# A change to a kernel

A Trainium2 kernel in raw Bass. Each change is traced through the code before it is run; then its result is given, and at the end why.

## The inputs

The reference program's inputs, by name, type and shape:

~~~text
x: float32 [32, 256, 128]
adj: float32 [32, 256, 256]
L0_gnn_w_se: float32 [3, 128]
L0_gnn_b_se: float32 [3]
L0_gnn_conv1_w: float32 [128, 128, 1]
L0_gnn_bn1_g: float32 [128]
L0_gnn_bn1_b: float32 [128]
L0_gnn_bn1_m: float32 [128]
L0_gnn_bn1_v: float32 [128]
L0_gnn_conv2_w: float32 [128, 128, 17]
L0_gnn_bn2_g: float32 [128]
L0_gnn_bn2_b: float32 [128]
L0_gnn_bn2_m: float32 [128]
L0_gnn_bn2_v: float32 [128]
L0_gnn_w_msg: float32 [128, 128]
L0_gnn_b_msg: float32 [128]
L0_gnn_w_ih: float32 [384, 256]
L0_gnn_b_ih: float32 [384]
L0_gnn_w_hh: float32 [384, 128]
L0_gnn_b_hh: float32 [384]
~~~

## The kernel

This version passes the check below. Parts that the changes do not touch are left out, as marked.

~~~python
from contextlib import ExitStack
import numpy as np
import concourse.bass as bass
from concourse import mybir
ALU = mybir.AluOpType
ACT = mybir.ActivationFunctionType
F32 = mybir.dt.float32
F32R = mybir.dt.float32r
P = 128
B = 32
N = 256
TAPS = 17
# ... lines 13 to 16 left out
C = GB * N
# ... lines 18 to 20 left out
JP = PAD // PH
CH = 512
NC = C // CH
MB = N // P
NB = CH // P
TG = TAPS // 4
SL = GB * J
QS = SL // NC
RUN = QS - 4 * JP
KIND = 16
# ... lines 31 to 38 stand in the diff
PRODUCTS = [
    (H3, S0123, True), (D2, S02, True), (D3, S13, False),
    (E1, S01, True), (F0, 0, True), (E3, S23, False),
    (F1, 1, False), (F2, 2, False), (F3, 3, False),
]
NP = len(PRODUCTS)
# ... lines 45 to 57 left out
def build(nc, xt_d, xn_d, adj_d, first_d, wsm_d, wcv_d, idn_d, bmsg_d, out_d):
    with ExitStack() as ctx:
        def sb(name, shape, dt=F32):
            return ctx.enter_context(nc.sbuf_tensor(name, shape, dt))
        def sem(name):
            return ctx.enter_context(nc.semaphore(name))
        x = sb("x", [P, C])
        xr = sb("xr", [P, 4, CH])
        xs, r = xr[:, 0:2, :], xr[:, 2:4, :]
        x_hi, x_lo = sb("x_hi", [P, C], F32R), sb("x_lo", [P, C], F32R)
# ... lines 68 to 74 stand in the diff
        cw_hi = sb("cw_hi", [P, TAPS + NSUM * TG, P], F32R)
        cw_lo = sb("cw_lo", [P, TAPS + NSUM * TG, P], F32R)
        w_hl = sb("w_hl", [P, 2, NW, P], F32R)
        w_hi, w_lo = w_hl[:, 0], w_hl[:, 1]
        first = sb("first", [P, P + MW + NPAR])
        w_first, wm, cst = first[:, 0:P], first[:, P:P + MW], first[:, P + MW:]
        idn = sb("idn", [P, P])
        vec = sb("vec", [P, NVEC])
        bias_rows = sb("bias_rows", [P, MW])
        idn4 = bias_rows[:, 0:P]
        S = sb("S", [P, Q, MB, 4, 4])
        sq3, sq, sqn = sb("sq3", [P, MB * 4, 3]), sb("sq", [P, MB * 4, 1]), sb("sqn", [P, MB * 4, 1])
# ... lines 87 to 96 stand in the diff
        mv = first[:, 96:P].rearrange("p (n s) -> p n s", s=2)
        rstd = mv[:, :, 1]
        shift = mv[:, :, 0].rearrange("p (n s) -> p n s", s=NB)
# ... lines 100 to 105 stand in the diff
        taps = xn
        tapsum = [x[:, i * CH:(i + 1) * CH].rearrange("p (g o) -> p g o", g=TG) for i in range(4)]
# ... lines 108 to 110 left out
        bmsg = z[0:2, 1, P:P + MW]
        w_hhr = z[:, 1, CH - P:CH]
        bank = [ctx.enter_context(nc.psum_tensor(f"bank{i}", [P, CH], F32)) for i in range(8)]
        conv1_bank = bank[0]
        msg_bank = [bank[1], bank[7]]
        lr_bank = [bank[6], bank[5]]
        turn_bank = [bank[6], bank[6], bank[6], bank[1]]
        turn_final_bank = [bank[0], bank[0], bank[1], bank[7]]
        r_bank, z_bank, in_bank, hn_bank = bank[2], bank[3], bank[4], bank[5]
        dist_bank = bank[2:6]
        z_final_bank = [bank[3], bank[2]]
        nmp_bank = bank[1]
        shared_bank, side_bank = bank[6], [bank[7], bank[0]]
# ... lines 124 to 144 left out
        nmp_done, mhi_ready, m_ready = sem("nmp_done"), sem("mhi_ready"), sem("m_ready")
        d_ready, vahi_ready, va_ready = sem("d_ready"), sem("vahi_ready"), sem("va_ready")
        h3hi_ready, h3_ready = sem("h3hi_ready"), sem("h3_ready")
        bn1_ready, idn_loaded, hhr_ready = sem("bn1_ready"), sem("idn_loaded"), sem("hhr_ready")
        elow_ready, ehigh_ready = sem("elow_ready"), sem("ehigh_ready")
# ... lines 150 to 156 stand in the diff
        bias_spread, bias_kept, bias_set = sem("bias_spread"), sem("bias_kept"), sem("bias_set")
        e_ready, ef_ready, vbhi_ready, vb_ready = sem("e_ready"), sem("ef_ready"), sem("vbhi_ready"), sem("vb_ready")
        slot_diff, slot_hi, slot_lo = sem("slot_diff"), sem("slot_hi"), sem("slot_lo")
        conv2_done, copy_ready, p_ready = sem("conv2_done"), sem("copy_ready"), sem("p_ready")
# ... lines 161 to 170 left out
        def chunk(t, k):
            return t[:, k * CH:(k + 1) * CH]
        def nodes(t, b, mb):
            return t[:, b * N + mb * P:b * N + (mb + 1) * P]
        def both_blocks(bank):
            return bank[:, 0:MB * MW].rearrange("p (m c) -> p m c", m=MB)
        def part(t, s, k):
            return t[:, s, k * QS:(k + 1) * QS]
        def early(t, s, n, k):
            return t[:, k * CH + s * QS:k * CH + (s + n) * QS].rearrange("p (s m) -> p s m", s=n)
        def late(t, s, k):
            return t[:, s - F0, k * QS:(k + 1) * QS]
# ... lines 183 to 194 stand in the diff
            return t.rearrange("p (h m b) -> p m h b", h=2, b=2)
# ... lines 196 to 202 stand in the diff
            return H[:, c, :].rearrange("p (k m) -> p k m", k=NC)[:, :, 2 * JP:2 * JP + RUN]
        def grid(t):
            return t.rearrange("p (k m) -> p k m", k=NC)
        def odd_e(k):
            return EF[:, k % 2, 0:4, :].rearrange("p (a two) (m h b) -> p a two m h b", two=2, h=2, b=2)[:, :, 1]
        def odd_nodes(k):
            return odd_e(k)[:, :, :, 1]
        def halved(k):
            return EF[:, k % 2, 0:4, :].rearrange("p (a two) j -> p a two j", two=2)[:, :, 0, :]
        def f32(ap):
            return ap.bitcast(F32)
        @block.sync
        def _(sp):
            def load_x(g, k):
                sp.dma_start(chunk(x, k), xt_d[g, :, k * CH:(k + 1) * CH]).then_inc(x_loaded[k], 16)
            def load_xs(g, k):
                sp.dma_start(xs[:, k % 2], xt_d[g, :, k * CH:(k + 1) * CH]).then_inc(xs_loaded[k % 2], 16)
# ... lines 220 to 222 left out
            def load_adj(g, pair):
                sp.dma_start(adj[:, pair % 2], adj_d[g, pair]).then_inc(adj_loaded[pair % 2], 16)
# ... lines 225 to 228 left out
            def store_last(g):
                def rows(a, b):
                    return out_d[g, :, a:b, :], xn[:, a:b, :]
                sp.wait_ge(out_ready, 4 * g + 1)
                sp.dma_start(*rows(0, NB)).then_inc(out_stored[0], 16)
                for k in (1, 2):
                    sp.wait_ge(act_out_ready, k)
                    sp.dma_start(*rows(NB * k, NB * k + NB)).then_inc(out_stored[k], 16)
                k = NC - 1
                sp.wait_ge(out_ready, 4 * g + 2)
                sp.dma_start(*rows(NB * k, NB * k + 2)).then_inc(out_stored[k], 16)
                sp.wait_ge(out_ready, 4 * g + 3)
                sp.dma_start(*rows(NB * k + 2, NB * k + NB)).then_inc(out_stored[k], 16)
            def load_adj_late(g, pair):
                sp.wait_ge(a_ready, 8 * g + 2 * pair - 2)
# ... lines 244 to 298 left out
        def _(pe):
            def mm(out, lhs, rhs, start=False, stop=False):
                return nc.tensor.matmul(out, lhs, rhs, start=start, stop=stop, skip_group_check=True)
            def three(out, w_h, w_l, v_h, v_l, start, stop):
                mm(out, w_h, v_h, start=start)
                mm(out, w_h, v_l)
                return mm(out, w_l, v_h, stop=stop)
# ... lines 306 to 314 left out
            def spread(bank, cols, start):
                rows = bmsg_r[:, :].rearrange("p (o d) -> p o d", o=1).broadcast_to([P, cols // MW, MW])
                return mm(bank[:, 0:cols].rearrange("p (m c) -> p m c", c=MW), ones_r[:, :], rows, start=start)
            def messages(g, b, first=False):
# ... lines 319 to 324 left out
                bank, k = msg_first_bank[b] if first else msg_bank[b % 2], b // 2
# ... lines 326 to 329 left out
                for mb in range(MB):
                    own = src.rearrange("p (n b) -> p b n", b=2)[:, b % 2, mb * P:(mb + 1) * P]
                    last = mm(out[:, mb], own, wm[:, :], stop=(mb == MB - 1))
                last.then_inc(msg_done, 1)
            def keep_bias():
                pe.wait_ge(msg_ready, 5)
                spread(msg_first_bank[4], MW, True).then_inc(bias_spread, 1)
# ... lines 337 to 346 left out
            def distances(g, q, first=False):
# ... lines 348 to 353 left out
                for mb in range(MB):
                    for i in range(4):
                        rows = slice(32 * i, 32 * i + KIND)
# ... lines 357 to 360 left out
            def gather(g, b, first):
                pair = b // 2
# ... lines 363 to 368 left out
                elif b % 2 == 0:
                    pe.wait_ge(m_ready, 4 * g + pair)
                for mb in range(MB):
                    last = mm(nmp_bank[:, :].rearrange("p (n b) -> p b n", b=2)[:, b % 2], msg[:, b, mb, :],
# ... lines 373 to 382 stand in the diff
                for wh, wl, s in taps:
                    at = HQ * (i >= NTE) + 2 * s
                    vh, vl = (t[:, i, :, at:at + RUN // 2] for t in (T_hi, T_lo))
                    last = three(bank, wh, wl, vh, vl, s == 0, False)
                last.then_inc(third_done, 1)
            def halves(n, extra, bank):
                slot, f = PRODUCTS[n][0:2]
                i = THIRD[slot]
                out = bank[:, :].rearrange("p (x h b) -> p h x b", h=2, b=2)
                for t in range(TG + extra):
                    w = TAPS - 1 if t == TG else (4 * t + f if f < 4 else TAPS + TG * (f - 4) + t)
                    m = t // 2
                    at = (2 * (t % 2) if i >= NTE else 1 + t % 2) * HQ + 2 * m
                    vh, vl = (v[:, i, :, at:at + RUN // 2].rearrange("p k (m b) -> p k m b", b=2) for v in (T_hi, T_lo))
                    last = three(out[:, t % 2].rearrange("p (k m) b -> p k m b", k=NC), cw_hi[:, w, :], cw_lo[:, w, :],
                                 vh, vl, False, t == TG + extra - 1)
                last.then_inc(conv2_done, 1)
            def conv2(g, n, first):
                slot, f, extra = PRODUCTS[n]
                if n == 0:
                    pe.wait_ge(h3_ready, 4 * g + 4)
                elif n == 1:
# ... lines 405 to 407 left out
                elif n == 3:
                    pe.wait_ge(vb_ready, 4 * g)
                if first:
                    pe.wait_ge(cw_ready, n + 1)
# ... lines 412 to 428 stand in the diff
                elif n in SIDES:
                    out = side_bank[SIDES.index(n)]
                else:
                    out = side_bank[PHASES.index(n) % 2]
                for t in range(TG + extra):
                    w = 4 * t if t == TG else (4 * t + f if f < 4 else TAPS + TG * (f - 4) + t)
                    if slot in THIRD:
                        vh, vl = (v[:, THIRD[slot], :, 2 * t:2 * t + RUN] for v in (T_hi, T_lo))
                    else:
                        vh, vl = (whole(v, slot, QS)[:, :, 2 * t:2 * t + RUN]
                                  for v in ((ec_hi, ec_lo) if slot < NE else (V_hi, V_lo)))
                    last = three(out[:, :], cw_hi[:, w, :], cw_lo[:, w, :], vh, vl, n in SHARED and t == 0,
                                 t == TG + extra - 1)
                last.then_inc(conv2_done, 1)
# ... lines 443 to 467 left out
            def mix_stage(g, first):
                for n in (0, 1, 3, 2, 4, 5, 6, 7, 8) if first else range(NP):
# ... lines 470 to 472 left out
                    elif n == 0:
# ... lines 474 to 478 left out
                    elif n == 2:
                        pe.wait_ge(exp_ready, 8 * g + 4)
                        pe.wait_ge(vb_ready, 4 * g)
                        third(g, 0)
# ... lines 483 to 488 stand in the diff
                        if n == 4:
                            pe.wait_ge(pre_ready, 2 * g)
                            distances(g, 1)
                        gather(g, n - 2, first)
# ... lines 493 to 503 stand in the diff
                if k >= 1:
                    pe.wait_ge(r_ready, 4 * g + k)
                part(r_bank, HHR, xk, start=True)
                if k >= 1:
                    pe.wait_ge(hn_ready, 4 * g + k)
                part(hn_bank, HHN, xk, start=True, stop=True)
                if k >= 1:
                    pe.wait_ge(z_ready, 4 * g + k)
                part(z_bank, HHZ, xk, start=True).then_inc(gx_done, 1)
# ... lines 513 to 518 left out
                if k >= 1:
                    part(r_bank, ICR, ck, stop=True).then_inc(rhn_done, 1)
# ... lines 521 to 530 left out
                if k == 0:
                    pe.wait_ge(c_ready, 4 * g + 4)
                    part(r_bank, ICR, ck, stop=True).then_inc(rhn_done, 1)
                part(in_bank, ICN, ck, stop=True).then_inc(in_done, 1)
                if k == 0 and not last:
                    conv1(g + 1, k)
                part(z_bank, ICZ, ck, stop=True).then_inc(z_done, 1)
            def turn(g, k, last):
# ... lines 539 to 541 left out
                elif k in (1, 2):
                    pe.wait_ge(y_ready, 4 * g + k)
                elif k == NC - 1 and not last:
                    pe.wait_ge(msg_ready, 8 * g + 15)
                for j in range(NB):
                    turned = nc.tensor.transpose(turn_bank[k][:, j * P:(j + 1) * P],
                                                 r[:, k % 2, j * P:(j + 1) * P], idn[:, :])
# ... lines 549 to 555 stand in the diff
                part(r_bank, HHR, xk, start=True)
                part(r_bank, IMR, mk)
                pe.wait_ge(hn_ready, 4 * g + k)
                part(hn_bank, HHN, xk, start=True, stop=True)
                part(r_bank, ICR, ck, stop=True).then_inc(rhn_done, 1)
                turn(g, k - 1, True)
                pe.wait_ge(narg_ready, 4 * g + k)
                part(in_bank, IMN, mk, start=True)
                part(in_bank, ICN, ck, stop=True).then_inc(in_done, 1)
                pe.wait_ge(z_ready, 4 * g + k)
                pe.wait_ge(r_ready, 4 * g + k + 1)
# ... lines 567 to 573 stand in the diff
                k = NC - 1
                pe.wait_ge(idn4_ready, 1)
# ... lines 576 to 598 left out
            def warm(out, n, blocks):
                rows = ones_r[:, :].rearrange("p (o d) -> p o d", o=1).broadcast_to([P, blocks, P])
# ... lines 601 to 621 left out
        def _(act):
            def v(c):
                return vec[:, c:c + 1]
            def split_x(g, k, first):
# ... lines 626 to 632 left out
                nc.scalar.activation(chunk(x_hi, k), src, ACT.Copy).then_inc(xhi_ready, 1)
            def relu1(g, k, first=False):
                act.wait_ge(conv1_done, 4 * g + k + 1)
                src = (conv1_first_bank[k] if first else conv1_bank)[:, :].rearrange("p (c m) -> p c m", c=PH)
                dst = H[:, :, k * QS + 2 * JP:k * QS + 2 * JP + RUN]
                nc.scalar.activation(dst, src, ACT.Relu, bias=v(SH1), scale=v(SC1)).then_inc(h_ready, 1)
            def message(g, b, first=False):
# ... lines 640 to 642 left out
                nc.scalar.activation(S[:, b // 4, :, b % 4, :], out[:, :, P:MW], ACT.Copy).then_inc(msg_ready, 1)
            def set_bias(g, b):
# ... lines 645 to 648 left out
                rows = bias_rows[:, :].rearrange("p (o d) -> p o d", o=1).broadcast_to([P, MB, MW])
                nc.scalar.activation(both_blocks(msg_bank[b % 2]), rows, ACT.Copy).then_inc(bias_set, 1)
            def keep_bias():
                act.wait_ge(bias_spread, 1)
                nc.scalar.activation(bias_rows[:, :], msg_first_bank[4][:, 0:MW], ACT.Copy).then_inc(bias_kept, 1)
            def operands(g, q, first=False):
# ... lines 655 to 658 left out
                nc.scalar.activation(LR[:, :, :], src[:, :].rearrange("p (i n) -> p i n", i=2),
                                     ACT.Copy).then_inc(lr_ready, 1)
            def weights(g, b):
                act.wait_ge(dist_done, 8 * g + b + 1)
                if b >= 4:
                    act.wait_ge(nmp_done, 8 * g + b - 3)
# ... lines 665 to 673 stand in the diff
            def d_hi(g, k):
                act.wait_ge(d_ready, 4 * g + k + 1)
                nc.scalar.activation(early(ec_hi, D2, 2, k), EF[:, k % 2, 8:10, :],
                                     ACT.Copy).then_inc(vahi_ready, 1)
            def slot_high(slot, src, done, n):
                act.wait_ge(done, n)
                dst = T_hi[:, THIRD[slot], :, 0:QS] if slot in THIRD else whole(V_hi, slot, QS)
# ... lines 681 to 696 stand in the diff
                if j == 0 and side == 0 and not first:
                    act.wait_ge(msg_ready, 8 * g + 8)
                elif j == 1:
                    act.wait_ge(p_ready, 2 * g + side + 1)
                elif j == 2:
# ... lines 702 to 709 stand in the diff
            def half(g, side, first):
                act.wait_ge(conv2_done, NP * g + (4 if first and side == 1 else SIDES[side] + 1))
                nc.scalar.activation(P1[:, side, :], side_bank[side][:, :], ACT.Identity, bias=v(SH2),
                                     scale=v(SC2)).then_inc(p_ready, 1)
            def relu2(g, c):
                act.wait_ge(t_ready, 4 * g + c + 1)
                nc.scalar.activation(phase(c_hi, c), inner(c), ACT.Relu).then_inc(chi_ready, 1)
# ... lines 717 to 722 left out
            def mix_stage(g, first):
                if first:
                    slot_high(E1, E_all[:, 1], elow_ready, 1)
                    act.wait_ge(hhr_loaded, 16)
                    nc.scalar.activation(w_hi[:, 1, :], w_hhr, ACT.Copy).then_inc(whi_ready, 1)
# ... lines 728 to 734 left out
                    nc.scalar.activation(tw_hi[:, 0:2 * NTE, :], tapsum3, ACT.Copy).then_inc(twhi_ready, 1)
# ... lines 736 to 760 left out
                    shared(g, 2, 1)
# ... lines 762 to 771 left out
                    return
                shared(g, 0, 0)
# ... lines 774 to 790 stand in the diff
                normalise_rows(g - 1, 0)
                normalise_rows(g - 1, 1)
# ... lines 793 to 814 left out
            def gru_stage(g, last):
                for k in range(NC):
# ... lines 817 to 848 left out
                    if final:
                        for h in range(2):
                            half = slice(h * N, (h + 1) * N)
# ... lines 852 to 856 left out
            act.dma_start(xr[:, 0], xt_d[0, :, 0:CH]).then_inc(xs_loaded[0], 16)
            rest = xr[:, 1:4, :].rearrange("p k n -> p (k n)")
            act.dma_start(rest, xt_d[0, :, CH:]).then_inc(xs_loaded[1], 16)
            act.wait_ge(first_loaded, 16)
            nc.scalar.activation(w_hi[:, 0, :], w_first, ACT.Copy).then_inc(whi_ready, 1)
            sums = cw_hi[:, TAPS:, :].rearrange("p (s g) o -> p s g o", g=TG)
            def sum_hi(s):
                nc.scalar.activation(sums[:, s], tapsum[s], ACT.Copy, scale=-1.0 if s == 2 else 1.0).then_inc(cwhi_ready, 1)
            def tap_hi(f):
                dst, src = (t[:, 0:TAPS - 1, :].rearrange("p (g k) o -> p g k o", k=4)[:, :, f] for t in (cw_hi, taps))
# ... lines 867 to 874 stand in the diff
                nc.scalar.activation(w_hi[:, NF:, :], w_rest.rearrange("p (a b) -> p a b", b=P),
                                     ACT.Copy).then_inc(whi_ready, 1)
# ... lines 877 to 885 left out
            nc.scalar.activation(cw_hi[:, TAPS - 1:TAPS, :], last_tap, ACT.Copy).then_inc(cwhi_ready, 1)
# ... lines 887 to 912 left out
        def _(pool):
            def rsqrt(dst, src, eps, n):
                shape = [P, dst.shape[1]]
                nc.gpsimd.tensor_tensor(dst, src, eps.broadcast_to(shape), ALU.add).then_inc(eps_added, 1)
                pool.wait_ge(eps_added, n)
                return nc.gpsimd.tensor_tensor(dst, dst, pconst[:, 2:3].broadcast_to(shape), ALU.pow)
            def pair(t, c):
                return t[:, c:c + 2]
            steps = [0]
            def step(dst, a, b, op):
                nc.gpsimd.tensor_tensor(dst, a, b, op).then_inc(pool_step, 1)
# ... lines 924 to 929 left out
            rsqrt(pair(vec, ISD1), pair(cst, V1), pconst[:, 0:1], 1).then_inc(eps_added, 1)
            pool.wait_ge(eps_added, 2)
            step(pair(vec, SC1), pair(vec, ISD1), pair(cst, G1), ALU.mult)
            step(pair(vec, TM1), pair(vec, SC1), pair(cst, M1), ALU.mult)
            nc.gpsimd.tensor_tensor(pair(vec, SH1), pair(cst, B1), pair(vec, TM1), ALU.subtract).then_inc(bn1_ready, 1)
            pool.wait_ge(bn1_ready, 1)
            half_c = pconst[:, 3:4]
            step(pair(vec, TM1), pair(cst, BIR), pair(cst, BHR), ALU.add)
            step(pair(vec, BR), pair(vec, TM1), half_c.broadcast_to([P, 2]), ALU.mult)
            nc.gpsimd.tensor_tensor(vec[:, BH:BH + 1], cst[:, BHN:BHN + 1], half_c, ALU.mult).then_inc(vec_ready, 1)
            def chunk_rstd(g, k):
                pool.wait_ge(mv_ready, 4 * g + k + 1)
                rsqrt(rstd[:, NB * k:NB * k + NB], mv[:, NB * k:NB * k + NB, 1], pconst[:, 1:2],
# ... lines 943 to 955 stand in the diff
                for k in range(NC):
# ... lines 957 to 962 left out
            for h in range(2):
                pool.wait_ge(eps_ready, h + 1)
                at = NB * (NC - 1) + 2 * h
                last = rstd[:, at:at + 2]
                nc.gpsimd.tensor_tensor(last, last, pconst[:, 2:3].broadcast_to([P, 2]), ALU.pow).then_inc(rstd_ready, 1)
        @block.vector
        def _(dve):
# ... lines 970 to 979 left out
            def setup_small():
                rows = H[:, :, :].rearrange("p c (k m) -> p (c k) m", k=NC)
                nc.vector.memset(f32(ones_r[:, :]), 0.0).then_inc(warm_ready, 1)
                dve.wait_ge(warm_ready, 1)
                nc.vector.memset(f32(ones_r[0:2, :]), 1.0).then_inc(warm_ready, 1)
                nc.vector.memset(rows[:, :, 0:2 * JP], 0.0)
                nc.vector.memset(rows[:, :, 2 * JP + RUN:QS], 0.0).then_inc(warm_ready, 1)
# ... lines 987 to 991 left out
                TT(w_lo[:, 0, :], w_first, f32(w_hi[:, 0, :]), ALU.subtract).then_inc(small_ready, 1)
            def setup_messages():
# ... lines 994 to 996 left out
                STT(bmsg_r[0:2, :], f32(bmsg_r[0:2, :]), con(KNM, 2), bmsg, ALU.mult,
                    ALU.add).then_inc(small_ready, 1)
# ... lines 999 to 1004 left out
            def setup_hhr_lo():
                dve.wait_ge(whi_ready, 2)
                TT(w_lo[:, 1, :], w_hhr, f32(w_hi[:, 1, :]), ALU.subtract).then_inc(hhr_ready, 1)
# ... lines 1008 to 1015 left out
            def setup_third():
                dst = tapsum3.rearrange("p (i s) o -> p i s o", i=NTE)
# ... lines 1018 to 1021 left out
            def setup_third_lo():
                dve.wait_ge(twhi_ready, 1)
                TT(tw_lo[:, 0:2 * NTE, :], tapsum3, f32(tw_hi[:, 0:2 * NTE, :]), ALU.subtract).then_inc(tw_ready, 1)
# ... lines 1025 to 1028 left out
            def setup_tap_lo(f, n):
                dve.wait_ge(cwhi_ready, n)
                dst, src, hi = (t[:, 0:TAPS - 1, :].rearrange("p (g k) o -> p g k o", k=4)[:, :, f]
                                for t in (cw_lo, taps, cw_hi))
                return STT(dst, src, -1.0 if f % 2 else 1.0, f32(hi), ALU.mult, ALU.subtract)
            def split_x(g, k, first):
                dve.wait_ge(xhi_ready, 4 * g + k + 1)
                src = chunk(x, k) if first else xs[:, k % 2]
                TT(chunk(x_lo, k), src, f32(chunk(x_hi, k)), ALU.subtract).then_inc(x_ready, 1)
            def shifted(a, n, q):
                flat = H[:, :, :].rearrange("p a b -> p (a b)")
                at = a * SL + q * QS + 2
                return flat[:, at:at + n * SL].rearrange("p (a b) -> p a b", a=n)[:, :, 0:QS]
            def early_differences(g, k):
                dve.wait_ge(h_ready, 4 * g + k + 1)
                TT(EF[:, k % 2, 8, :], part(H, 2, k), part(H, 3, k), ALU.subtract)
                TT(EF[:, k % 2, 9, :], part(H, 3, k), shifted(0, 1, k)[:, 0], ALU.subtract).then_inc(d_ready, 1)
# ... lines 1046 to 1054 left out
            def slots_e_high():
                flat = H[:, :, :].rearrange("p a b -> p (a b)")
# ... lines 1057 to 1065 left out
            def slot_low(slot, src, n):
                dve.wait_ge(slot_hi, n)
                dst, hi = ((t[:, THIRD[slot], :, 0:QS] for t in (T_lo, T_hi)) if slot in THIRD
                           else (whole(t, slot, QS) for t in (V_lo, V_hi)))
                TT(dst, src.rearrange("p (k m) -> p k m", k=NC), f32(hi), ALU.subtract).then_inc(slot_lo, 1)
            def late_differences_e(g, k):
                cols = slice(k * QS, (k + 1) * QS)
                TT(EF[:, k % 2, 0:2, :], H[:, 0:2, cols], H[:, 2:4, cols], ALU.subtract)
                TT(EF[:, k % 2, 2:4, :], H[:, 2:4, cols], shifted(0, 2, k), ALU.subtract).then_inc(e_ready, 1)
            def late_differences_f(g, k):
                dve.wait_ge(e_ready, 4 * g + k - 3)
                first_e = EF[:, k % 2, :, :].rearrange("p a b -> p (a b)")[:, 2:QS + 2]
# ... lines 1078 to 1086 stand in the diff
                TT(out[:, :, 0], even, odd, ALU.subtract)
                TT(out[:, :, 1, 0:HQ // 2 - 1], even[:, :, 1:], odd[:, :, 0:HQ // 2 - 1], ALU.subtract).then_inc(ef_ready, 1)
                dve.wait_ge(odd_step, 4 * g + k - 3)
                TT(ahead, ahead, behind, ALU.subtract).then_inc(third_ready, 1)
# ... lines 1091 to 1105 stand in the diff
                dve.wait_ge(t_ready, 4 * g + side + 1)
                out, own = (b[:, :].rearrange("p (x h b) -> p x h b", h=2, b=2) for b in (side_bank[side], shared_bank))
                odd = hn[:, 0, side * (CH // 2):(side + 1) * (CH // 2)].rearrange("p (x o b) -> p x o b", o=1, b=2)
                TT(out, own, odd.broadcast_to([P, CH // 4, 2, 2]), ALU.add).then_inc(copy_ready, 1)
            def rows(g, q, first=False):
                dve.wait_ge(msg_ready, 8 * g + 4 * q + 4)
                if not first or q == 1:
                    dve.wait_ge(lr_done, 2 * g + q)
                s = S[:, q].rearrange("p m b c -> p (m b) c")[:, :, 0:3]
                s2 = s.rearrange("p e (o c) -> p e o c", o=1).broadcast_to([P, MB * 4, 2, 3])
                left, right = (U[:, i].rearrange("p m b k -> p (m b) k") for i in range(2))
                hi, lo = (left[:, :, c:c + 6].rearrange("p e (o c) -> p e o c", o=2) for c in (0, 6))
                twice = right[:, :, 0:12].rearrange("p e (o h c) -> p e o h c", o=2, h=2)
                at = 6 * g + 3 * q
                nc.vector.tensor_copy(hi, s2)
                TT(sq3[:, :, :], s, s, ALU.mult).then_inc(rows_step, 1)
                dve.wait_ge(rows_step, at + 1)
                TT(lo, s2, f32(hi), ALU.subtract)
                TS(twice[:, :, :, 0, :], f32(hi), 2.0, None, ALU.mult)
                TT(sq[:, :, :], sq3[:, :, 0:1], sq3[:, :, 1:2], ALU.add).then_inc(rows_step, 1)
                dve.wait_ge(rows_step, at + 2)
                TS(twice[:, :, :, 1, :], f32(lo), 2.0, None, ALU.mult)
                for dst in (sqn[:, :, :], left[:, :, SQH:SQH + 1], right[:, :, SQH + 2:SQH + 3]):
                    last = STT(dst, sq[:, :, :], -1.0, sq3[:, :, 2:3], ALU.mult, ALU.subtract)
                last.then_inc(rows_step, 1)
                dve.wait_ge(rows_step, at + 3)
                TT(left[:, :, SQL:SQL + 1], sqn[:, :, :], f32(left[:, :, SQH:SQH + 1]), ALU.subtract)
                TT(right[:, :, SQL + 2:SQL + 3], sqn[:, :, :], f32(right[:, :, SQH + 2:SQH + 3]),
                   ALU.subtract).then_inc(rows_ready, 1)
            def mask(g, b):
                if b % 2 == 0:
                    dve.wait_ge(adj_loaded[b // 2 % 2], 32 * g + 16 * (b // 4) + 16)
                dve.wait_ge(exp_ready, 8 * g + b + 1)
                TT(A[b % 4], A[b % 4], adj[:, b // 2 % 2, b % 2].rearrange("p m n -> p (m n)"),
# ... lines 1140 to 1146 stand in the diff
                TT(inner(c), grid(P1[:, c % 2, :]), phase(x[:, :], c), ALU.add).then_inc(t_step, 1)
            def conv_sum(g, c, first):
                dve.wait_ge(conv2_done, NP * g + PHASES[c] + 1)
                dve.wait_ge(t_step, 4 * g + 4)
                STT(inner(c), grid(side_bank[c % 2][:, :]), v(SC2 if c < 2 else NSC2), inner(c), ALU.mult,
                    ALU.add).then_inc(t_ready, 1)
            def conv_lo(g, c):
                dve.wait_ge(chi_ready, 4 * g + c + 1)
                STT(phase(c_lo, c), inner(c), 0.0, f32(phase(c_hi, c)), ALU.max, ALU.subtract).then_inc(c_ready, 1)
            def node_rows(k):
                return xn[:, NB * k:NB * k + NB, :]
            def residual(g, k):
                dve.wait_ge(turn_done, 4 * g + k + 1)
                dve.wait_ge(xn_loaded[k], 16 * g + 16)
                STT(node_rows(k), node_rows(k), 4.0, turn_bank[k][:, :].rearrange("p (a d) -> p a d", a=NB), ALU.mult,
                    ALU.add).then_inc(y_ready, 1)
# ... lines 1163 to 1177 left out
            def norm_shift(g, k):
                at = slice(NB * k, NB * k + NB)
                dve.wait_ge(rstd_ready, 4 * g + k + 1)
                STT(mv[:, at, 0], mv[:, at, 0], -1.0, rstd[:, at], ALU.mult, ALU.mult).then_inc(shift_ready, 1)
            def final_chunk(g):
# ... lines 1183 to 1187 left out
                STT(hk, rk, 1.0, hk, ALU.add, ALU.mult).then_inc(gated_ready, 1)
                dve.wait_ge(gated_ready, 4 * g + k + 1)
                dve.wait_ge(in_done, 4 * g + k + 1)
                TT(hk, hk, in_bank[:, :], ALU.add).then_inc(narg_ready, 1)
# ... lines 1192 to 1194 left out
                TT(rk, chunk(x, k), hk, ALU.subtract).then_inc(diff_ready, 1)
# ... lines 1196 to 1198 left out
                for h in range(2):
                    half = slice(h * N, (h + 1) * N)
                    dve.wait_ge(z_ready, 4 * g + k + 1 + h)
                    STT(rk[:, half], zk[:, half], -1.0, rk[:, half], ALU.add, ALU.mult).then_inc(f_ready, 1)
                for h in range(2):
                    rows = range(NB * k + 2 * h, NB * k + 2 * h + 2)
# ... lines 1205 to 1213 left out
                    at = slice(rows[0], rows[0] + 2)
                    TS(rstd[:, at], mv[:, at, 1], 4.0 * EPS, None, ALU.add).then_inc(eps_ready, 1)
# ... lines 1216 to 1224 left out
            def mix_stage(g, prev):
# ... lines 1226 to 1228 left out
                def stats_done(k):
                    norm(lambda: dve.wait_ge(stats_ready, 4 * prev + k + 1))
# ... lines 1231 to 1291 left out
                late_differences(2)
                late_differences(3)
# ... lines 1294 to 1309 stand in the diff
                base(g, 2, first)
                norm_stats(prev, 3)
                stats_done(3)
# ... lines 1313 to 1316 left out
                norm_shift(prev, 0)
                norm_shift(prev, 1)
# ... lines 1319 to 1326 stand in the diff
                mask(g, 6)
                sums_lo(g, 1)
                add_third(g, 0)
                conv_lo(g, 0)
                mask(g, 7)
# ... lines 1332 to 1340 left out
            def gru_stage(g, last):
                for k in range(NC):
# ... lines 1343 to 1345 left out
                    rk, zk, hk = r[:, k % 2, :], z[:, k % 2, :], hn[:, k % 2, :]
                    if last and k == 2:
# ... lines 1348 to 1353 stand in the diff
                    if not last and k in (1, 2):
# ... lines 1355 to 1357 left out
                        h3_lo(g + 1, k)
# ... lines 1359 to 1366 stand in the diff
                        early_differences(g + 1, k)
                        h3_lo(g + 1, k)
                    dve.wait_ge(n_ready, 4 * g + k + 1)
                    TT(rk, chunk(x, k), hk, ALU.subtract).then_inc(diff_ready, 1)
# ... lines 1371 to 1374 left out
                    STT(rk, zk, -1.0, rk, ALU.add, ALU.mult).then_inc(f_ready, 1)
# ... lines 1376 to 1394 left out
            TT(tapsum[4], tapsum[0], tapsum[3], ALU.add).then_inc(tapsum_ready, 1)
# ... lines 1396 to 1423 left out
    return negate, np.eye(P, dtype=np.float32)
# ... lines 1425 to 1460 left out
~~~

## The check

Each version is built for the chip and then run in the instruction-level simulator with its race detector on. The run must end, and the outputs must be finite and agree with the reference within bounds. A version can fail by a data race, a semaphore race, a deadlock, NaN or inf, wrong values, a read of memory that it has not written, or a refusal by the build. The simulator fills memory that was never written with NaN and refuses most reads of bytes that still belong to an earlier tile. The race detector takes semaphore waits and drains, with what follows from them, as order. Queue order serves between TensorE's matmuls and transposes, except in the row-tile case below; on another engine it does not order a compute instruction's write after an earlier compute instruction's read, whatever the distance. It also counts as data races, when nothing orders them, two engines on one PSUM bank and 32-partition quadrant, reads included; two matmuls from different row tiles of one tiling mode into one bank and quadrant; and two Pool instructions in which different Q7 cores both read or both write the same 16 partitions, the cores being counted from each operand's start partition. A wait on an engine's compute instruction covers its earlier compute instructions. Most reads of SBUF or PSUM bytes last written under another tensor's name are refused, padding included.

## Change 1, to the kernel above

~~~diff
--- before.py
+++ after.py
@@ -31,8 +31,9 @@
 Q = GB // 4
 MW = P + 4
 D2, D3, H3, F0, F1, F2, F3, E1, E3 = range(9)
-NE, NV, NT, NTE = 3, 2, 4, 2
-THIRD = {7: 0, 8: 1, 5: 2, 6: 3}
+NE, NV, NT, NTE = 3, 1, 5, 2
+THIRD = {7: 0, 8: 1, 3: 2, 5: 3, 6: 4}
+PAIRS = ((2, 0), (3, 2), (4, 3))
 HQ = QS // 2
 S01, S02, S13, S23, S0123 = range(4, 9)
 NSUM = 5
@@ -68,7 +69,7 @@
         xn = sb("xn", [P, C // P, P])
         adj = sb("adj", [P, 2, 2, MB, N])
         H = sb("H", [P, PH, SL])
-        EF = sb("EF", [P, 2, 11, QS])
+        EF = sb("EF", [P, 2, 12, QS])
         V_hi, V_lo = sb("V_hi", [P, NV, SL], F32R), sb("V_lo", [P, NV, SL], F32R)
         T_hi, T_lo = sb("T_hi", [P, NT, NC, 3 * HQ], F32R), sb("T_lo", [P, NT, NC, 3 * HQ], F32R)
         tw_hi, tw_lo = sb("tw_hi", [P, NT * 2, P], F32R), sb("tw_lo", [P, NT * 2, P], F32R)
@@ -87,10 +88,9 @@
         U = sb("U", [P, 2, MB, 4, 32], F32R)
         LR = sb("LR", [P, 2, N], F32R)
         msg = sb("msg", [P, GB, MB, P])
-        m_hi, m_lo = sb("m_hi", [P, 2 * CH], F32R), sb("m_lo", [P, 2 * CH], F32R)
         ec_hi, ec_lo = sb("ec_hi", [P, C + CH], F32R), sb("ec_lo", [P, C + CH], F32R)
         c_hi, c_lo = ec_hi[:, CH:], ec_lo[:, CH:]
-        ones_r, bmsg_r = m_hi[:, 0:P], m_hi[:, P:P + MW]
+        ones_r, bmsg_r = V_hi[:, 0, 0:P], V_hi[:, 0, P:P + MW]
         z, hn = sb("z", [P, 2, CH]), sb("hn", [P, 2, CH])
         A = [z[:, 0], r[:, 0], z[:, 1], r[:, 1]]
         stats = first[:, 0:96].rearrange("p (n s) -> p n s", s=6)
@@ -100,6 +100,7 @@
         pconst = sb("pconst", [P, 5])
         ef = EF[:, :, :, :].rearrange("p u a b -> p (u a b)")
         P1 = hn
+        f0_odd = EF[:, 0, 8:10, :].rearrange("p r j -> p (r j)")[:, 0:CH // 2]
         E_all = ef[:, 0:4 * SL].rearrange("p (c j) -> p c j", c=4)
         F_one = ef[:, 4 * SL:5 * SL]
         w_rest = ef[:, 0:(NW - NF) * P]
@@ -150,7 +151,7 @@
         hhr_loaded = sem("hhr_loaded")
         third_done, pre_ready = sem("third_done"), sem("pre_ready")
         odd_step, third_ready, vchi_ready, vc_ready = sem("odd_step"), sem("third_ready"), sem("vchi_ready"), sem("vc_ready")
-        thirds_kept = sem("thirds_kept")
+        thirds_kept, first_kept, add_ready = sem("thirds_kept"), sem("first_kept"), sem("add_ready")
         f_step = sem("f_step")
         tsum_ready, twhi_ready, tw_ready = sem("tsum_ready"), sem("twhi_ready"), sem("tw_ready")
         idn4_ready, eps_ready = sem("idn4_ready"), sem("eps_ready")
@@ -183,12 +184,15 @@
         def whole(t, s, width):
             if s < NE:
                 return t[:, 0:C].rearrange("p (k m) -> p k m", k=NC)[:, :, s * QS:s * QS + width]
-            return t[:, s - F0, :].rearrange("p (k m) -> p k m", k=NC)[:, :, 0:width]
+            return t[:, s - F1, :].rearrange("p (k m) -> p k m", k=NC)[:, :, 0:width]
         def pair_sums(t, k):
-            if k < 2:
-                at = k * (3 * HQ)
-                return (T_hi if t is m_hi else T_lo)[:, k].rearrange("p k m -> p (k m)")[:, at:at + CH]
-            return t[:, (k - 2) * CH:(k - 1) * CH]
+            if k < NC - 1:
+                at = (3 * HQ) * (k > 0)
+                return t[:, k].rearrange("p k m -> p (k m)")[:, at:at + CH]
+            flat = t[:, 3:5].rearrange("p a k m -> p a (k m)")
+            return flat[:, :, 6 * HQ:6 * HQ + CH // 2]
+        def nmp_as(t):
+            return nmp_bank[:, :] if len(t.shape) == 2 else nmp_bank[:, :].rearrange("p (a n) -> p a n", a=2)
         def tap_pairs(f):
             return taps[:, 0:TAPS - 1, :].rearrange("p (s two k) o -> p s two k o", two=2, k=4)[:, :, :, f]
         def nodes_apart(t):
@@ -196,7 +200,7 @@
         def nodes_woven(t):
             return t.rearrange("p (m h b) -> p m h b", h=2, b=2)
         def next_diff(k):
-            return EF[:, k % 2, 10, :].rearrange("p (a j) -> p a j", a=2)[:, :, 0:HQ - 2]
+            return EF[:, k % 2, 10:12, :].rearrange("p r (a j) -> p (r a) j", a=2)[:, 0:3, 0:HQ - 2]
         def phase(t, c):
             return t.rearrange("p (k c m) -> p c k m", k=NC, c=PH)[:, c]
         def inner(c):
@@ -373,10 +377,11 @@
                               A[b % 4][:, mb * N:(mb + 1) * N], start=(b % 2 == 0 and mb == 0), stop=(mb == MB - 1))
                 last.then_inc(nmp_done, 1)
             def third(g, i):
-                n = (3, 5, 7, 8)[i]
+                n = (3, 5, 4, 7, 8)[i]
                 if i == NTE:
                     pe.wait_ge(tw_ready, 2)
-                bank = dist_bank[(0, 1, 0, 0)[i]][:, CH // 2 * (i == 3):CH // 2 * (i == 3) + CH // 2]
+                at = CH // 2 * (i in (2, 4))
+                bank = dist_bank[(0, 1, 1, 0, 0)[i]][:, at:at + CH // 2]
                 taps = [(tw_hi[:, 2 * i + s], tw_lo[:, 2 * i + s], s) for s in range(2)]
                 if PRODUCTS[n][2]:
                     taps.append((cw_hi[:, TAPS - 1], cw_lo[:, TAPS - 1], 2))
@@ -412,17 +417,19 @@
                 if n == 0 and not first:
                     pe.wait_ge(y_ready, 4 * g - 1)
                 if n in (1, 2):
-                    pe.wait_ge(copy_ready, 6 * g + n)
+                    pe.wait_ge(copy_ready, n if first else 5 * g + 1 + n)
                 elif n == 3 and first:
                     pe.wait_ge(copy_ready, 2)
+                elif n == 4 and not first:
+                    pe.wait_ge(add_ready, g)
                 elif n >= 4:
-                    pe.wait_ge(copy_ready, 6 * g + (3, 4, 4, 5, 6)[n - 4])
+                    pe.wait_ge(copy_ready, (3, 4, 4, 5, 6)[n - 4] if first else 5 * g + (0, 4, 4, 5, 6)[n - 4])
                 if n in SHARED[1:] and not first:
                     pe.wait_ge(pre_ready, 2 * g - 2 + SHARED.index(n))
                     halves(n, extra, shared_bank)
                     return
-                if n >= 7 and not first:
-                    halves(n, extra, side_bank[n - 7])
+                if n in (4, 7, 8) and not first:
+                    halves(n, extra, side_bank[n == 8])
                     return
                 if n in SHARED:
                     out = shared_bank
@@ -483,6 +490,8 @@
                         third(g, 1)
                         turn_rows(g, 1)
                     elif n == 3:
+                        pe.wait_ge(vc_ready, 4 * g)
+                        third(g, 2)
                         gather(g, 0, first)
                         gather(g, 1, first)
                     elif n in (4, 6, 8):
@@ -493,11 +502,10 @@
                         gather(g, n - 1, first)
                     elif n == 5:
                         pe.wait_ge(exp_ready, 8 * g + 5)
-                        pe.wait_ge(vc_ready, 4 * g)
-                        third(g, 2)
                         third(g, 3)
+                        third(g, 4)
             def gates(g, k, last):
-                xk, mk, ck = ((f(a, k), f(b, k)) for f, a, b in ((chunk, x_hi, x_lo), (pair_sums, m_hi, m_lo), (chunk, c_hi, c_lo)))
+                xk, mk, ck = ((f(a, k), f(b, k)) for f, a, b in ((chunk, x_hi, x_lo), (pair_sums, T_hi, T_lo), (chunk, c_hi, c_lo)))
                 def part(out, w, v, start=False, stop=False):
                     return three(out[:, :], w_hi[:, w, :], w_lo[:, w, :], v[0], v[1], start, stop)
                 pe.wait_ge(x_ready, 4 * g + k + 1)
@@ -549,7 +557,7 @@
                 turned.then_inc(turn_done, 1)
             def gates_final(g):
                 k = NC - 1
-                xk, mk, ck = ((f(a, k), f(b, k)) for f, a, b in ((chunk, x_hi, x_lo), (pair_sums, m_hi, m_lo), (chunk, c_hi, c_lo)))
+                xk, mk, ck = ((f(a, k), f(b, k)) for f, a, b in ((chunk, x_hi, x_lo), (pair_sums, T_hi, T_lo), (chunk, c_hi, c_lo)))
                 def part(out, w, v, start=False, stop=False):
                     return three(out[:, :], w_hi[:, w, :], w_lo[:, w, :], v[0], v[1], start, stop)
                 pe.wait_ge(r_ready, 4 * g + k)
@@ -567,7 +575,7 @@
                 for h in range(2):
                     half = slice(h * N, (h + 1) * N)
                     for w, v in ((HHZ, xk), (IMZ, mk), (ICZ, ck)):
-                        last = three(z_final_bank[h][:, half], w_hi[:, w, :], w_lo[:, w, :], v[0][:, half], v[1][:, half],
+                        last = three(z_final_bank[h][:, half], w_hi[:, w, :], w_lo[:, w, :], *((t[:, half] if len(t.shape) == 2 else t[:, h]) for t in v),
                                      w == HHZ, w == ICZ)
                     last.then_inc(z_done, 1)
             def turn_final(g):
@@ -665,9 +673,9 @@
                 nc.scalar.activation(A[b % 4], dist_bank[b % 4][:, :], ACT.Exp).then_inc(exp_ready, 1)
             def sums_hi(g, pair):
                 act.wait_ge(nmp_done, 8 * g + 2 * pair + 2)
-                if pair < 2:
-                    act.wait_ge(conv2_done, NP * g + (4, 6)[pair])
-                nc.scalar.activation(pair_sums(m_hi, pair), nmp_bank[:, :], ACT.Copy).then_inc(mhi_ready, 1)
+                act.wait_ge(conv2_done, NP * g + (4, 6, 6, 9)[pair])
+                dst = pair_sums(T_hi, pair)
+                nc.scalar.activation(dst, nmp_as(dst), ACT.Copy).then_inc(mhi_ready, 1)
             def h3_hi(g, k):
                 act.wait_ge(h_ready, 4 * g + k + 1)
                 nc.scalar.activation(early(ec_hi, H3, 1, k)[:, 0], part(H, 3, k), ACT.Copy).then_inc(h3hi_ready, 1)
@@ -681,16 +689,19 @@
                 nc.scalar.activation(dst, src.rearrange("p (k m) -> p k m", k=NC), ACT.Copy).then_inc(slot_hi, 1)
             def late_hi(g, k):
                 act.wait_ge(ef_ready, 4 * g + k - 3)
-                nc.scalar.activation(V_hi[:, :, k * QS:(k + 1) * QS], EF[:, k % 2, 4:6, :], ACT.Copy)
+                nc.scalar.activation(V_hi[:, 0, k * QS:(k + 1) * QS], EF[:, k % 2, 4, :], ACT.Copy)
                 nc.scalar.activation(T_hi[:, 0:NTE, k, 0:HQ].rearrange("p a (m b) -> p a m b", b=2), odd_nodes(k), ACT.Copy)
                 nc.scalar.activation(T_hi[:, 0:NTE, k, HQ:], halved(k), ACT.Copy).then_inc(vbhi_ready, 1)
+            def keep_first(g):
+                act.wait_ge(third_done, 5 * g - 2)
+                nc.scalar.activation(f0_odd, dist_bank[1][:, CH // 2:], ACT.Copy).then_inc(first_kept, 1)
             def keep_thirds(g):
-                act.wait_ge(third_done, 4 * g)
+                act.wait_ge(third_done, 5 * g)
                 act.wait_ge(t_step, 4 * g + 4)
                 nc.scalar.activation(hn[:, 0, :], dist_bank[0][:, :], ACT.Copy).then_inc(thirds_kept, 1)
             def late_hi_f(g, k):
                 act.wait_ge(third_ready, 4 * g + k - 3)
-                nc.scalar.activation(T_hi[:, NTE:, k, 0:QS], EF[:, k % 2, 6:8, :], ACT.Copy)
+                nc.scalar.activation(T_hi[:, NTE:, k, 0:QS], EF[:, k % 2, 5:8, :], ACT.Copy)
                 nc.scalar.activation(T_hi[:, NTE:, k, QS:QS + HQ - 2], next_diff(k), ACT.Copy).then_inc(vchi_ready, 1)
             def shared(g, j, side, first=False):
                 act.wait_ge(conv2_done, NP * g + (3 if first and j == 1 else SHARED[j] + 1))
@@ -702,8 +713,8 @@
                     act.wait_ge(t_ready, 4 * g + side + 1)
                 nc.scalar.activation(side_bank[side][:, :], shared_bank[:, :], ACT.Copy).then_inc(copy_ready, 1)
             def pre(g, i):
-                act.wait_ge(third_done, 4 * g - 3 + i)
-                act.wait_ge(copy_ready, 6 * g + 2 * i + 2)
+                act.wait_ge(third_done, 5 * g - (4, 2)[i])
+                act.wait_ge(copy_ready, 5 * g + 3 + i)
                 src = dist_bank[i][:, 0:CH // 2].rearrange("p (x o b) -> p x o b", o=1, b=2).broadcast_to([P, CH // 4, 2, 2])
                 nc.scalar.activation(shared_bank[:, :].rearrange("p (x h b) -> p x h b", h=2, b=2), src,
                                      ACT.Copy).then_inc(pre_ready, 1)
@@ -774,17 +785,18 @@
                 late_hi(g, 2)
                 shared(g, 0, 1)
                 weights(g, 0)
+                late_hi(g, 3)
                 weights(g, 1)
-                late_hi(g, 3)
+                late_hi_f(g, 2)
+                late_hi_f(g, 3)
                 weights(g, 2)
                 weights(g, 3)
                 half(g, 0, first)
-                late_hi_f(g, 2)
                 pre(g, 0)
                 operands(g, 1)
                 half(g, 1, first)
-                late_hi_f(g, 3)
-                shared(g, 1, 0)
+                keep_first(g)
+                act.wait_ge(add_ready, g)
                 shared(g, 1, 1)
                 pre(g, 1)
                 sums_hi(g, 0)
@@ -867,8 +879,8 @@
                 nc.scalar.activation(dst, src, ACT.Copy, scale=-1.0 if f % 2 else 1.0).then_inc(cwhi_ready, 1)
             def pair_taps_hi():
                 act.wait_ge(tsum_ready, 2)
-                for i in (2, 3):
-                    last = nc.scalar.activation(tw_hi[:, 2 * i:2 * i + 2, :], tap_pairs(i)[:, :, 0], ACT.Copy)
+                for i, f in PAIRS:
+                    last = nc.scalar.activation(tw_hi[:, 2 * i:2 * i + 2, :], tap_pairs(f)[:, :, 0], ACT.Copy)
                 last.then_inc(twhi_ready, 1)
             def gates_hi():
                 act.wait_ge(gatesw_loaded, 16)
@@ -943,13 +955,14 @@
                       4 * g + k + 3).then_inc(rstd_ready, 1)
             pool.wait_ge(cw_ready, NP)
             step(tap_pairs(3)[:, :, 0], tap_pairs(3)[:, :, 0], tap_pairs(3)[:, :, 1], ALU.add)
+            nc.gpsimd.tensor_tensor(tap_pairs(0)[:, :, 0], tap_pairs(0)[:, :, 0], tap_pairs(0)[:, :, 1], ALU.add)
             nc.gpsimd.tensor_tensor(tap_pairs(2)[:, :, 0], tap_pairs(2)[:, :, 0], tap_pairs(2)[:, :, 1], ALU.add)
             nc.gpsimd.tensor_scalar(tap_pairs(3)[:, :, 0], tap_pairs(3)[:, :, 0], -1.0, None,
                                     ALU.mult).then_inc(tsum_ready, 1)
             pool.wait_ge(tsum_ready, 2)
             pool.wait_ge(twhi_ready, 2)
-            for f in (2, 3):
-                at = slice(2 * f, 2 * f + 2)
+            for i, f in PAIRS:
+                at = slice(2 * i, 2 * i + 2)
                 last = nc.gpsimd.tensor_tensor(tw_lo[:, at, :], tap_pairs(f)[:, :, 0], f32(tw_hi[:, at, :]), ALU.subtract)
             last.then_inc(tw_ready, 1)
             with pool.Fori(0, NG - 1) as g:
@@ -1078,9 +1091,10 @@
                 e = [EF[:, k % 2, i, :] for i in range(8)]
                 TT(nodes_apart(e[7]), nodes_woven(e[3]), nodes_woven(first_e), ALU.subtract)
                 TT(nodes_apart(e[6]), nodes_woven(e[2]), nodes_woven(e[3]), ALU.subtract)
-                TT(EF[:, k % 2, 4:6, :], EF[:, k % 2, 0:2, :], EF[:, k % 2, 1:3, :], ALU.subtract).then_inc(f_step, 1)
+                TT(nodes_apart(e[5]), nodes_woven(e[0]), nodes_woven(e[1]), ALU.subtract)
+                TT(e[4], e[1], e[2], ALU.subtract).then_inc(f_step, 1)
                 dve.wait_ge(f_step, 4 * g + k - 3)
-                ahead, behind = EF[:, k % 2, 6:8, 0:HQ], EF[:, k % 2, 6:8, HQ:]
+                ahead, behind = EF[:, k % 2, 5:8, 0:HQ], EF[:, k % 2, 5:8, HQ:]
                 TT(next_diff(k), ahead[:, :, 2:], behind[:, :, 0:HQ - 2], ALU.subtract).then_inc(odd_step, 1)
                 even, odd = odd_e(k)[:, :, :, 0], odd_nodes(k)
                 out = halved(k).rearrange("p a (s m b) -> p a s m b", s=2, b=2)
@@ -1091,15 +1105,22 @@
             def late_lo(g, k):
                 cols = slice(k * QS, (k + 1) * QS)
                 dve.wait_ge(vbhi_ready, 4 * g + k - 3)
-                TT(V_lo[:, :, cols], EF[:, k % 2, 4:6, :], f32(V_hi[:, :, cols]), ALU.subtract)
+                TT(V_lo[:, 0, cols], EF[:, k % 2, 4, :], f32(V_hi[:, 0, cols]), ALU.subtract)
                 lo, hi = (t[:, 0:NTE, k, 0:HQ].rearrange("p a (m b) -> p a m b", b=2) for t in (T_lo, T_hi))
                 TT(lo, odd_nodes(k), f32(hi), ALU.subtract)
                 TT(T_lo[:, 0:NTE, k, HQ:], halved(k), f32(T_hi[:, 0:NTE, k, HQ:]), ALU.subtract).then_inc(vb_ready, 1)
             def late_lo_f(g, k):
                 dve.wait_ge(vchi_ready, 4 * g + k - 3)
-                TT(T_lo[:, NTE:, k, 0:QS], EF[:, k % 2, 6:8, :], f32(T_hi[:, NTE:, k, 0:QS]), ALU.subtract)
+                TT(T_lo[:, NTE:, k, 0:QS], EF[:, k % 2, 5:8, :], f32(T_hi[:, NTE:, k, 0:QS]), ALU.subtract)
                 TT(T_lo[:, NTE:, k, QS:QS + HQ - 2], next_diff(k), f32(T_hi[:, NTE:, k, QS:QS + HQ - 2]),
                    ALU.subtract).then_inc(vc_ready, 1)
+            def add_first(g):
+                dve.wait_ge(conv2_done, NP * g + 4)
+                dve.wait_ge(first_kept, g)
+                dve.wait_ge(p_ready, 2 * g + 1)
+                out, own = (b[:, :].rearrange("p (x h b) -> p x h b", h=2, b=2) for b in (side_bank[0], shared_bank))
+                odd = f0_odd.rearrange("p (x o b) -> p x o b", o=1, b=2)
+                TT(out, own, odd.broadcast_to([P, CH // 4, 2, 2]), ALU.add).then_inc(add_ready, 1)
             def add_third(g, side):
                 dve.wait_ge(conv2_done, NP * g + 6)
                 dve.wait_ge(thirds_kept, g)
@@ -1140,7 +1161,8 @@
                    ALU.mult).then_inc(a_ready, 1)
             def sums_lo(g, pair):
                 dve.wait_ge(mhi_ready, 4 * g + pair + 1)
-                TT(pair_sums(m_lo, pair), nmp_bank[:, :], f32(pair_sums(m_hi, pair)),
+                dst = pair_sums(T_lo, pair)
+                TT(dst, nmp_as(dst), f32(pair_sums(T_hi, pair)),
                    ALU.subtract).then_inc(m_ready, 1)
             def base(g, c, first):
                 dve.wait_ge(p_ready, 2 * g + c % 2 + 1)
@@ -1294,16 +1316,19 @@
                 late_lo(g, 2)
                 mask(g, 0)
                 late_lo(g, 3)
+                late_lo_f(g, 2)
+                late_lo_f(g, 3)
                 residual(prev, NC - 1)
                 mask(g, 1)
                 norm_stats(prev, 0)
                 mask(g, 2)
+                mask(g, 3)
+                add_first(g)
                 norm_stats(prev, 1)
+                stats_done(1)
                 for k in range(NC):
                     dve.wait_ge(x_loaded[k], 16 * g + 16)
                 base(g, 0, first)
-                stats_done(1)
-                mask(g, 3)
                 norm_mean(0)
                 norm_mean(1)
                 norm_stats(prev, 2)
@@ -1319,8 +1344,6 @@
                 sums_lo(g, 0)
                 norm_shift(prev, 2)
                 norm_shift(prev, 3)
-                late_lo_f(g, 2)
-                late_lo_f(g, 3)
                 mask(g, 4)
                 mask(g, 5)
                 conv_sum(g, 0, first)
@@ -1348,6 +1371,8 @@
                         normalise(g, 0)
                     if not last and k == 0:
                         split_x(g + 1, 0, False)
+                    if not last and k == 2:
+                        rows(g + 1, 0)
                     dve.wait_ge(r_ready, 4 * g + k + 1)
                     dve.wait_ge(hn_ready, 4 * g + k + 1)
                     STT(hk, rk, 1.0, hk, ALU.add, ALU.mult).then_inc(gated_ready, 1)
@@ -1359,8 +1384,6 @@
                     dve.wait_ge(gated_ready, 4 * g + k + 1)
                     dve.wait_ge(in_done, 4 * g + k + 1)
                     TT(hk, hk, in_bank[:, :], ALU.add).then_inc(narg_ready, 1)
-                    if not last and k == 2:
-                        rows(g + 1, 0)
                     if k >= 1:
                         residual(g, k - 1)
                     if not last and k < NC - 1:
~~~

### Trace

1. The hunks in order.
- Constants: NV 2→1, NT 4→5, THIRD gains F0 at index 2, F2→3, F3→4; PAIRS added.
- EF grows from 11 to 12 rows.
- m_hi/m_lo removed; ones_r and bmsg_r move into V_hi[:, 0].
- f0_odd aliases EF[:, 0, 8:10]; semaphores first_kept, add_ready added.
- `whole` indexes V by `s - F1`; pair_sums lives wholly in T; nmp_as added; next_diff covers 3 of 4 half rows.
- `third` has five entries; i=2 goes to dist_bank[1] upper half.
- conv2: new copy_ready counts, add_ready wait, n=4 through `halves`.
- PE mix_stage: third(g,2) at n=3; gates read T; gates_final slices 3-D operands.
- ACT: sums_hi waits, late_hi, keep_first, third_done counts ×5, reordering, shared(g,1,0) removed.
- PAIRS in ACT and Pool setup; a Pool add on tap_pairs(0).
- DVE: e[5]/e[4] differences, add_first, sums_lo, reordering, rows moved earlier.

2. Shapes. C/P rows of xn with NB=4, NC=4 give C=2048, GB=8. `inner` against `grid(P1)` gives RUN=128, and `RUN // 2` = 64. With TAPS=17, pad 8, PH=4, JP=2: QS=136, HQ=68, SL=544 (the defining lines are left out). A T slot is 4×204=816 elements.

3. Space per partition. Removed: m 2×4096 B, V 2×2176 B = 12544 B. Added: T 2×3264, tw 2×1024, EF 2×544 = 9664 B. The total shrinks.

4. Does `whole` still serve the first group? F1 gives index 0. F0 is now in THIRD, and conv2, slot_high and slot_low test `slot in THIRD` first, so `s - F1 = -1` is not reached in the printed lines. `late(t, s, k)` keeps `s - F0`; no printed caller exists.

5. ones_r and bmsg_r in V_hi[:, 0, 0:260]; 260 ≤ 544, same dtype, written and read under the name V_hi. Readers on TensorE: `warm`, `spread` (messages, keep_bias). The first overwrite is slot_high(F1) in the first mix_stage. Previously slot F0 was written into V index 0 and the constants lived in m_hi, overwritten only by sums_hi pair 2. The question: is the last `spread` (keep_bias, after `msg_ready ≥ 5`) ordered before slot_high(F1)? ACT's `keep_bias` waits `bias_spread ≥ 1`, which covers that spread and the earlier PE reads if it stands before slot_high(F1) on ACT. Those positions are left out. Later groups use set_bias from bias_rows, so ones_r is no longer needed there.

6. copy_ready counts. Group 0 gives 6. Each later group gives shared(0,0), shared(0,1), shared(1,1), add_third 0, add_third 1 = 5. Base before group g is 5g+1. g=1: values 7..11. n=1 waits 7, n=2 waits 8. n=5,6 wait 5g+4=9 (shared(1,1)), n=7 10, n=8 11. pre(g,0) waits 8, pre(g,1) waits 9. For g=2: base 11, 12..16; n=1 waits 12. The add_third increments come after conv2_done NP·g+6, which needs 9, so the ACT and DVE increments are in a fixed order.

7. third_done. Five per group from g=1, base 5g−5. pre(g,0) waits 5g−4 (third 0). pre(g,1) and keep_first wait 5g−2 (third 2), so the ACT reads of dist_bank[1] follow both PE writes into it. keep_thirds waits 5g. All values are reachable and unique.

8. third(g,2) into bank[3] columns 256:512 with `start` at s==0 clears the bank's bits; third 1's lower half is complete and only read afterwards, so its data stays. The earlier reader, weights(g,1), is covered by `exp_ready ≥ 8g+4` at n==2. `distances(g,1)` at n==4 rewrites bank[3] after `pre_ready ≥ 2g`, pre(g,1), which follows keep_first on ACT and so covers it. `third` uses n=4, extra True: cw tap 16 at s=2, at=HQ+4, ending at 136; correct range for i ≥ NTE.

9. halves(4) accumulates into side_bank[0]=bank[7] without start, onto add_first's data. The bank's bits were set by n=1's matmuls over all 512 columns; n=1 itself accumulates onto shared(0,0). add_first waits conv2_done NP·g+4 (n=3 finished in shared_bank), `p_ready ≥ 2g+1` (half 0 read bank 7), first_kept. ACT reads shared_bank in shared(g,1,1) only after `add_ready ≥ g`, so no two-engine PSUM overlap; pre(g,1) follows. DVE reads one PSUM input.

10. Deadlock? ACT: late_hi(3), weights 1, late_hi_f(2), late_hi_f(3) need third_ready, made in late_differences(2,3), before late_lo on DVE. DVE: mask(0) needs weights 0, late_lo(3) needs late_hi(3), late_lo_f needs vchi: all earlier on ACT, provided weights 1 needs only distances(g,0). PE third(g,2) needs vc_ready 4g, then gathers need masks 0,1, which precede add_first on DVE. keep_first follows operands(g,1) and half(g,1); add_first follows mask 3; conv2 n=3 needs pre(g,0). Whether gathers at n==3 and the conv2 call come in an order that needs base or rows(g,1) is left out. base(g,0) now follows add_first; weights ≥4 come after pre(g,1). No cycle appears in the printed lines.

11. f0_odd: EF[:,0,8:10] first 256 of 272. keep_first writes; earlier readers are d_hi (ACT, previous gru_stage) and the D low part on DVE. keep_first follows third_done, whose PE had run conv2 n=1 on those results. Row 10,11 next_diff does not overlap. early_differences(g+1,0) rewrites rows 8,9 on DVE after add_first's read; the h_ready chain passes through PE's add_ready wait, which orders it.

12. pair_sums in T. Pair 0: slot 0, 0:512, after conv2_done +4 (n=3). Pair 1: slot 1, 204:716, +6. Pair 2: slot 2, 204:716, +6 covers n=4 and third 2. Pair 3: slots 3,4, 408:664, +9. In group 0 the order 0,1,3,2,4,… gives F0 fifth, covered by 6. Slot 0 chunk 0 (0:204) and chunks 1,2 overlap mk(0), read by gates k=0. Next group's late_hi(k=0,1) in gru_stage: chunk 0 is 0:204, chunk 1 204:408. late_hi(k=1) writes slot 1 204:408, as in the passing code. late_hi_f(k=1) now writes slot 2 204:408, inside mk(2); slots 3,4 chunk 1 ends at 408, clear of mk(3). The question is whether late_hi_f(g+1,1) runs after gates k=2 completes. Its position is left out; the choice of 408 for pair 3 suggests chunks 0,1 are written before gates 3, so chunk 1 of slot 2 is safe only if written after gates 2 has read mk(2), with a covering wait such as one on z_done.

13. mk(3) as a [P,2,256] moving operand against a [P,512] output: counts match; gates_final uses `t[:, h]` of 256. In `gates`, k=3 passes the 3-D view whole.

14. Pool: the tap_pairs(0) add, after cw_ready NP, touches the same partitions per core; tsum_ready's increment covers it. rows(g+1,0) waits `msg_ready ≥ 8g+12`, now before r_ready at k=2; ACT's message(g+1,3) position relative to anything needing DVE k=2 is left out.

15. Weighing. Counts agree, PSUM accesses are ordered, no certain fault shows. The riskiest access is keep_first/add_first around banks 3, 6, 7, closed by `act.wait_ge(add_ready, g)` and `pre_ready ≥ 2g`. Open: the late_hi_f write into mk(2) and ones_r in V_hi, both resting on unseen lines. The forecast is a pass, with a data race as the next likeliest.

Verdict before the run: it passes the check (chance of passing: 57 in 100).

### Result

The version passed the check.

## Why change 1 passed

A near version failed with a data race:

~~~text
PsumBankConflict: PSUM bank conflict (core 0): DVE READ(bank6) and the earlier Activation READ(bank6) both use PSUM bank 6, partitions 0-31, and nothing orders them: the earlier instruction is Activation instruction #173 and engine DVE is only synchronized with Activation instructions through #172.
Prior Instruction I-1636 : ACT Activation wait:S[p_ready]>=R[Activation_tmp_1619] out=[dt.float32@bank0_set:[[512, 128], [1, 512]]] in=[dt.float32@bank6_set:[[512, 128], [1, 512]], 0, 1, 0] func=ActivationFunctionType.Copy  update:S[copy_ready]++1
[cut]
~~~

From that version to this one:

~~~diff
--- before.py
+++ after.py
@@ -716,6 +716,4 @@
                 act.wait_ge(third_done, 5 * g - (4, 2)[i])
                 act.wait_ge(copy_ready, 5 * g + 3 + i)
-                if i == 1:
-                    act.wait_ge(add_ready, g)
                 src = dist_bank[i][:, 0:CH // 2].rearrange("p (x o b) -> p x o b", o=1, b=2).broadcast_to([P, CH // 4, 2, 2])
                 nc.scalar.activation(shared_bank[:, :].rearrange("p (x h b) -> p x h b", h=2, b=2), src,
@@ -799,4 +797,5 @@
                 half(g, 1, first)
                 keep_first(g)
+                act.wait_ge(add_ready, g)
                 shared(g, 1, 1)
                 pre(g, 1)
~~~

The riskiest place is bank 6, `shared_bank`. Before the change ScalarE alone copied it into both side banks at this stage, through `shared(g, 1, 0)` and `shared(g, 1, 1)`. The change replaces the first copy with VectorE's `add_first`, so two engines now read bank 6 after `conv2_done` reaches `NP * g + 4`.

The check counts two engines on one bank and quadrant as a race, reads included. The Trainium skill's page "PSUM — Partial Sum Buffer" agrees: a ScalarE read overlapping a VectorE read raises `PSUM_COLLISION`.

The line that holds is `act.wait_ge(add_ready, g)` before `shared(g, 1, 1)`. The near version had that wait inside `pre`, under `if i == 1`. There it ordered ScalarE's later write of bank 6 but came after the read.

I-1636 reads bank6, writes bank0, waits on `p_ready` and increments `copy_ready`. That is `shared(g, 1, 1)`, since `side_bank[1]` is `bank[0]`. The message is cut before naming the VectorE reader; it is `add_first`, since the moved wait that cured the race is on `add_ready`, which only `add_first` increments, and the other VectorE reader of bank 6 in this mix stage, `add_third`, waits on `thirds_kept`, which comes after this copy. Its waits on ScalarE are `first_kept` and `p_ready`, and `keep_first` stands directly before the copy, which fits synchronisation through #172 against #173.

Moving the wait one call earlier orders the read and still precedes `pre(g, 1)`. On the chip: not run.

The trace in hindsight. Step 9 decided it: it paired `add_first` with `shared(g, 1, 1)` on `shared_bank` and closed the pair with `add_ready ≥ g`, the line the near version misplaced. One sentence of step 10 is false as written: of the four ScalarE calls it lists, only `late_hi_f` waits on `third_ready`, while `late_hi` waits on `ef_ready` and `weights` on `dist_done`. Its conclusion stands.

The simulator pass settles the open doubts for the checker: `ones_r` and `bmsg_r` in `V_hi` (step 5), cycles through unprinted ordering (steps 10, 14), and `late_hi_f` against `mk(2)` (step 12). It also accepted the 3-D moving operand (step 13).

Step 2 inferred PH, JP, GB and QS, whose values rest on left-out lines. Step 6's six `copy_ready` increments for group 0 fit the printed counts, but the calls that make them are mostly left out. Steps 9 and 11 assumed the unprinted `SHARED`, `SIDES` and n=1 waits.

To carry over. When a change moves one of several reads of a PSUM bank to a second engine, list every access of that bank by the first engine, reads included, and check that the ordering wait stands before the earliest one that can overlap. Where nothing else orders the two reads, a wait placed only before the next write comes too late.
